# A change to a kernel

A Trainium2 kernel in raw Bass. Each change is traced through the code before it is run; then its result is given, and at the end why.

## The inputs

From the reference program:

~~~python
kernel_name = 'mk_adaln_d2_jaxref_r8_e86b7f'
~~~

The reference program's inputs, by name, type and shape:

~~~text
L0_attn_x: float32 [8, 1024, 128]
L0_attn_Wq: float32 [512, 128]
L0_attn_Wk: float32 [512, 128]
L0_attn_Wv: float32 [1024, 128]
L0_ffn_w_q: float32 [128, 2048]
L0_ffn_bn_gamma: float32 [2048]
L0_ffn_bn_beta: float32 [2048]
L0_ffn_keys: float32 [8, 32, 2, 128]
L0_ffn_down_embed: float32 [1024, 128]
L0_ffn_up_embed: float32 [1024, 128]
L0_c: float32 [8, 128]
L0_wmod: float32 [128, 768]
L1_attn_W_qkva: float32 [384, 128]
L1_attn_gamma: float32 [128]
L1_ffn_W_r: float32 [128, 128]
L1_ffn_W_k: float32 [128, 128]
L1_ffn_W_v: float32 [128, 128]
L1_ffn_mu_r: float32 [128]
L1_ffn_mu_k: float32 [128]
L1_c: float32 [8, 128]
L1_wmod: float32 [128, 768]
~~~

## The kernel

This version passes the check below. Parts that the changes do not touch are left out, as marked.

~~~python
from contextlib import ExitStack
import concourse.bass as bass
from concourse import mybir
P = 128
B, N, D = 8, 1024, 128
TB = N // P
TT = B * TB
H, R = 8, 64
G = 16
NK, TOPK = 32, 8
STEPS_LOOP = 79
LN_EPS, BN_EPS, NORM_EPS = 1e-5, 1e-5, 1e-12
HALF = N // 2
ALU = mybir.AluOpType
ACT = mybir.ActivationFunctionType
AX = mybir.AxisListType
F32 = mybir.dt.float32
F32R = mybir.dt.float32r
BF16 = mybir.dt.bfloat16
U32 = mybir.dt.uint32
def spread(ap, axis, count):
    ap = ap.unsqueeze(axis)
    shape = list(ap.shape)
    shape[axis] = count
    return ap.broadcast_to(shape)
class Chain:
    def __init__(self, eng, sem, base):
        self.eng, self.sem, self.base, self.n = eng, sem, base, 0
    def __call__(self, instruction):
        self.n += 1
        instruction.then_inc(self.sem, 1)
        self.eng.wait_ge(self.sem, self.base + self.n)
# ... lines 33 to 45 left out
def build_modulation(nc, tag, cT, wmod, mod, last_gate, ones, banks):
    with ExitStack() as ctx:
        c_sb = ctx.enter_context(nc.sbuf_tensor(f"c_sb{tag}", [P, B], F32))
        w_sb = ctx.enter_context(nc.sbuf_tensor(f"wmod_sb{tag}", [P, 6 * D], F32))
        e_sb = ctx.enter_context(nc.sbuf_tensor(f"e_sb{tag}", [P, 3, B], F32))
        scb = ctx.enter_context(nc.sbuf_tensor(f"scb{tag}", [P, B, P], F32))
        tmp = ctx.enter_context(nc.sbuf_tensor(f"gate_tmp{tag}", [P, 2, B, D], F32))
        loaded = ctx.enter_context(nc.semaphore(f"mod_loaded{tag}"))
        exp_done = ctx.enter_context(nc.semaphore(f"mod_exp{tag}"))
        silu_ready = ctx.enter_context(nc.semaphore(f"mod_silu{tag}"))
        bank_full = ctx.enter_context(nc.semaphore(f"mod_full{tag}"))
        bank_free = ctx.enter_context(nc.semaphore(f"mod_free{tag}"))
        steps = ctx.enter_context(nc.semaphore(f"mod_steps{tag}"))
        block = ctx.enter_context(nc.Block())
        @block.sync
        def _(sp):
            sp.dma_start(c_sb[:], cT).then_inc(loaded, 16)
            sp.dma_start(w_sb[:], wmod).then_inc(loaded, 16)
        @block.scalar
        def _(act):
            act.wait_ge(loaded, 32)
            nc.scalar.activation(e_sb[:, 0, :], c_sb[:], ACT.Exp, scale=-1.0).then_inc(exp_done, 1)
        @block.tensor
        def _(pe):
            pe.wait_ge(loaded, 32)
            pe.wait_ge(silu_ready, 1)
            for b in range(B):
                if b >= 2:
                    pe.wait_ge(bank_free, b - 1)
                for k in range(2):
                    mm = nc.tensor.matmul(banks[b % 2][:, k * 512:k * 512 + 384], scb[:, b, :],
                                          w_sb[:, k * 384:(k + 1) * 384], start=True, stop=True)
                mm.then_inc(bank_full, 1)
        @block.vector
        def _(dve):
            link = Chain(dve, steps, 0)
            if ones is not None:
                link(nc.vector.memset(ones[:], 1.0))
            dve.wait_ge(exp_done, 1)
            link(nc.vector.tensor_scalar(e_sb[:, 1, :], e_sb[:, 0, :], 1.0, None, ALU.add))
            link(nc.vector.reciprocal(e_sb[:, 2, :], e_sb[:, 1, :]))
            link(nc.vector.tensor_tensor(e_sb[:, 1, :], e_sb[:, 2, :], c_sb[:], ALU.mult))
            nc.vector.tensor_copy(scb[:], spread(e_sb[:, 1, :], 2, P)).then_inc(silu_ready, 1)
            for b in range(B):
                dve.wait_ge(bank_full, b + 1)
                chunks = [banks[b % 2][:, k * 512:k * 512 + 384].rearrange("p (j d) -> p j d", j=3) for k in range(2)]
                nc.vector.tensor_copy(mod[:, 0:3, b, :], chunks[0]).then_inc(steps, 1)
                nc.vector.tensor_copy(mod[:, 3:5, b, :], chunks[1][:, 0:2]).then_inc(steps, 1)
                link.n += 2
                nc.vector.tensor_copy(last_gate[:, b, :], chunks[1][:, 2]).then_inc(bank_free, 1)
            dve.wait_ge(bank_free, B)
            dve.wait_ge(steps, link.n)
            for j in (1, 4):
                link(nc.vector.tensor_scalar(mod[:, j], mod[:, j], 1.0, None, ALU.add))
            for g in (mod[:, 2], last_gate[:]):
                link(nc.vector.tensor_scalar(tmp[:, 0], g, 0.0, 2.0, ALU.is_ge, ALU.mult))
                link(nc.vector.scalar_tensor_tensor(tmp[:, 1], g, -1.0, g, ALU.mult, ALU.max))
                link(nc.vector.tensor_scalar(tmp[:, 1], tmp[:, 1], 0.25, None, ALU.max))
                link(nc.vector.scalar_tensor_tensor(g, tmp[:, 0], -1.0, tmp[:, 1], ALU.add, ALU.mult))
def build_attention(nc, x_dram, w_qk, wv, xt, mod, ident, ident_dram, half_neg, bank2, ring, obank, x_scratch):
    with ExitStack() as ctx:
        def sb(name, shape, dt=F32):
            return ctx.enter_context(nc.sbuf_tensor(name, shape, dt))
        def sem(name):
            return ctx.enter_context(nc.semaphore(name))
# ... lines 111 to 154 left out
        def iteration_uses(b, h):
            g, last = b * H + h, b == B - 1
            found = []
            if not (last and h == H - 1):
                found += [("a", g + 1, i, k) for i in range(TB) for k in range(2)]
                found += [("v", g + 1, k) for k in range(2)] + [("r", g + 1)]
            if h == H - 2 and not last:
                found += [("t", b + 1, k) for k in range(2)]
            if not (last and h >= H - 2):
                found += [("p", g + 2, k) for k in range(2)]
            return found
# ... lines 166 to 174 left out
        def located(b, kind, ahead, *rest):
            b1 = b if isinstance(b, int) else 1
            return place[(kind, (b1 + ahead if kind == "t" else b1 * H + ahead), *rest)]
        def shift(b, value, per):
            return value if isinstance(b, int) else (b - 1) * per + value
        def bank_of(at):
            return at % 2
        def filled(b, at):
            return shift(b, at // 2 + 1, per_batch // 2)
# ... lines 184 to 194 left out
        def batches(eng, body):
            body(0, True, False)
            with eng.Fori(1, B - 1) as b:
                body(b, False, False)
            body(B - 1, False, True)
        def product_at(s):
            if s >= 10:
                return 0, 0, s - 10
            return (1, 1, s - 2) if s >= 2 else (1, 0, s + 6)
        block = ctx.enter_context(nc.Block())
        @block.sync
        def _(sp):
            sp.dma_start(xt[:, 0:TB, :], x_dram[:, 0:TB, :]).then_inc(x_loaded, 16)
            sp.dma_start(w_qk_sb[:], w_qk).then_inc(w_loaded, 16)
            sp.dma_start(ident[:], ident_dram).then_inc(w_loaded, 16)
            sp.dma_start(wv_sb[:], wv).then_inc(w_loaded, 16)
            for b in range(1, B):
                sp.dma_start(xt[:, b * TB:(b + 1) * TB, :], x_dram[:, b * TB:(b + 1) * TB, :]).then_inc(x_loaded, 16)
            def max_row(g, h):
                sp.wait_ge(neg_ready, g + 2)
                for i in range(TB):
                    sp.dma_start(q_lm[h % 2][R:R + 1, i * P:(i + 1) * P].bitcast(F32), neg_max[i:i + 1, :].bitcast(F32)).then_inc(row_ready, 16)
            def body(b, first, last):
                for h in range(H):
                    if h == 1 and not first:
                        sp.wait_ge(x_ready, b)
                        sp.dma_start(x_scratch[:, bass.ds((b - 1) * TB, TB), :], xt[:, bass.ds((b - 1) * TB, TB), :]).then_inc(x_stored, 16)
                    if not (last and h == H - 1):
                        max_row(b * H + h + 1, h + 1)
            max_row(0, 0)
            batches(sp, body)
            sp.wait_ge(x_ready, B)
            sp.dma_start(x_scratch[:, (B - 1) * TB:, :], xt[:, (B - 1) * TB:, :]).then_inc(x_stored, 16)
        @block.gpsimd
        def _(pool):
            for s in primed:
                nc.gpsimd.sem_inc(s, 1)
            pool.wait_ge(consts, 5)
            def rstd(n):
                pool.wait_ge(var_ready, n)
                nc.gpsimd.tensor_tensor(stats[:, 3, :], stats[:, 2, :], half_neg[:, 0:TB], ALU.pow).then_inc(rstd_ready, 1)
            def second_k(g, h):
                pool.wait_ge(hi_ready, 6 * g + 6)
                if not (isinstance(g, int) and g < 2):
                    pool.wait_ge(st_full[3], 4 * (g - 1))
                nc.gpsimd.sem_inc(turns, 1)
                nc.gpsimd.tensor_copy(k_h1[h % 2][0:R, :], k_hl[h % 2][0:R, :].bitcast(F32)).then_inc(k2_ready, 1)
            def body(b, first, last):
                for h in range(H):
                    g = b * H + h
                    for s in range(2 * TB):
                        if s == 4 and not (last and h == H - 1):
                            second_k(g + 1, h + 1)
                        if not first and h == 2 and s == 1:
                            rstd(2 * b + 1)
                        if not last and h == 4 and s == 1:
                            rstd(2 * b + 2)
            rstd(1)
            second_k(0, 0)
            batches(pool, body)
            rstd(2 * B)
        @block.scalar
        def _(act):
            def wait_full(b, at):
                act.wait_ge(ring_full[bank_of(at)], filled(b, at))
            def turned_h(b, ahead):
                for k in range(2):
                    at = located(b, "t", ahead, k)
                    wait_full(b, at)
                    nc.scalar.activation(hT[:, k * HALF:(k + 1) * HALF], ring[bank_of(at)][:], ACT.Copy).then_inc(hT_ready, 1)
            def q_and_k(b, h):
                s = h % 2
                if not (isinstance(b, int) and b * H + h < 2):
                    act.wait_ge(st_full[3], 4 * (b * H + h - 1))
                for k in range(2):
                    cols = slice(k * HALF, (k + 1) * HALF)
                    at = located(b, "p", h, k)
                    wait_full(b, at)
                    bank = ring[bank_of(at)]
                    nc.scalar.activation(q_hh[s][0:R, cols], bank[0:R, :], ACT.Copy).then_inc(hi_ready, 1)
                    nc.scalar.activation(k_hl[s][0:R, cols], bank[R:P, :], ACT.Copy).then_inc(hi_ready, 1)
                    nc.scalar.activation(q_hh[s][R:P, cols], bank[0:R, :], ACT.Copy).then_inc(hi_ready, 1)
            def v_out(b, h):
                g = b * H + h
                if not (isinstance(b, int) and g < 2):
                    act.wait_ge(o_full[1], 4 * (g - 1))
                for k in range(2):
                    at = located(b, "v", h, k)
                    wait_full(b, at)
                    nc.scalar.activation(v_one[h % 2][:, 4 * k:4 * k + 4, 0:D], ring[bank_of(at)][:].rearrange("p (m d) -> p m d", m=4), ACT.Copy).then_inc(v_ready, 1)
            def negated_max(b, h):
                at = located(b, "r", h)
                wait_full(b, at)
                act.wait_ge(row_ready, (b * H + h) * 16 * TB + 1)
                nc.scalar.activation(neg_max[:], ring[bank_of(at)][0:TB, 0:P], ACT.Copy, scale=-1.0).then_inc(neg_ready, 1)
            def exponentials(b, h, s):
                g, half, i = b * H + h, s // TB, s % TB
                if i == 0 and not (isinstance(b, int) and g == 0):
                    act.wait_ge(o_full[1], 2 * (2 * g + half) - 2)
                act.wait_ge(st_full[s % 4], 4 * g + s // 4 + 1)
                nc.scalar.activation(probs[:, half, i, :], st[s % 4], ACT.Exp).then_inc(st_free[s % 4], 1)
            def body(b, first, last):
                for h in range(H):
                    more = not (last and h == H - 1)
                    for s in range(2 * TB):
                        exponentials(b, h, s)
                        if s == 12 and more:
                            v_out(b, h + 1)
                        if s == 13 and more:
                            negated_max(b, h + 1)
                        if s == 14 and h == H - 2 and not last:
                            turned_h(b, 1)
                    if not (last and h >= H - 2):
                        q_and_k(b, h + 2)
            act.wait_ge(consts, 5)
            turned_h(0, 0)
            q_and_k(0, 0)
            v_out(0, 0)
            negated_max(0, 0)
            q_and_k(0, 1)
            batches(act, body)
# ... lines 316 to 323 left out
            def wait_full(b, at):
                dve.wait_ge(ring_full[bank_of(at)], filled(b, at))
# ... lines 326 to 348 left out
            def tiles_of(b):
                return xt[:, bass.ds(b * TB, TB), :] if not isinstance(b, int) else xt[:, b * TB:(b + 1) * TB, :]
            def row(j, b):
                return spread(mod[:, j, bass.ds(b, 1), :].rearrange("p o d -> p (o d)"), 1, TB)
            def first_norm(link, n, b, count):
                norm_step(link, n, tiles_of(b), h_tok[:], row(1, b), row(0, b), count, h_ready)
            def second_norm(link, n, b, count):
                norm_step(link, n, tiles_of(b), tiles_of(b), row(4, b), row(3, b), count, h2_ready, (x_stored, 16 * b + 16))
            def q_and_k(b, h):
                s, g = h % 2, b * H + h
                if not (isinstance(b, int) and g < 2):
                    dve.wait_ge(st_full[3], 4 * (g - 1))
                for k in range(2):
                    cols = slice(k * HALF, (k + 1) * HALF)
                    bank = ring[bank_of(located(b, "p", h, k))]
                    dve.wait_ge(hi_ready, 6 * g + 3 * k + 3)
                    nc.vector.tensor_tensor(q_lm[s][0:R, cols], bank[0:R, :], q_hh[s][0:R, cols].bitcast(F32), ALU.subtract).then_inc(lo_ready, 1)
                    nc.vector.tensor_tensor(k_hl[s][R:P, cols], bank[R:P, :], k_hl[s][0:R, cols].bitcast(F32), ALU.subtract).then_inc(lo_ready, 1)
            def row_maxima(b, h, i):
                if i == 0 and not (isinstance(b, int) and b * H + h == 0):
                    dve.wait_ge(max_ready, b * H + h)
                for k in range(2):
                    at = located(b, "a", h, i, k)
                    wait_full(b, at)
                    nc.vector.tensor_reduce(maxes[:, i, k:k + 1], ring[bank_of(at)][:], AX.X, ALU.max).then_inc(rows_maxed, 1)
            def whole_max(b, h):
                g = b * H + h
                dve.wait_ge(rows_maxed, (g + 1) * 2 * TB + 1)
                if not (isinstance(b, int) and g == 0):
                    dve.wait_ge(neg_ready, g + 1)
                nc.vector.tensor_tensor(row_max[:], maxes[:, :, 0], maxes[:, :, 1], ALU.max).then_inc(max_ready, 1)
# ... lines 380 to 390 left out
            def residual(link, b):
                for r in range(2):
                    dve.wait_ge(o_read[r], (b + 1) * (4 * H) + 1)
                link(nc.vector.tensor_tensor(acc[:], acc[:], row(2, b), ALU.mult))
                nc.vector.tensor_tensor(tiles_of(b), tiles_of(b), acc[:], ALU.add).then_inc(x_ready, 1)
                dve.wait_ge(x_ready, b + 1)
# ... lines 397 to 450 left out
            def take(b, at):
                if at >= 2:
                    sem_, count = released(b, at - 2)
                    pe.wait_ge(sem_, count + 1)
                return ring[bank_of(at)]
            def give(at, instruction):
                instruction.then_inc(ring_full[bank_of(at)], 1)
            def turn_h(b, ahead):
                pe.wait_ge(h_ready, b + ahead + 1)
                for k in range(2):
                    at = located(b, "t", ahead, k)
                    bank = take(b, at)
                    for i in range(4):
                        mm = nc.tensor.transpose(bank[:, i * P:(i + 1) * P], h_tok[:, 4 * k + i, :], ident[:])
                    give(at, mm)
            def q_and_k(b, h, batch):
                pe.wait_ge(hT_ready, 2 * batch + 3)
                for k in range(2):
                    at = located(b, "p", h, k)
                    bank = take(b, at)
                    give(at, nc.tensor.matmul(bank[:], w_qk_sb[:, h % H, :], hT[:, k * HALF:(k + 1) * HALF], start=True, stop=True))
            def v_of(b, h):
                for k in range(2):
                    at = located(b, "v", h, k)
                    bank = take(b, at)
                    for i in range(4):
                        t = 4 * k + i
                        mm = nc.tensor.matmul(bank[:, i * D:(i + 1) * D], hT[:, t * P:(t + 1) * P], wv_sb[:, h % H, :], start=True, stop=True)
                    give(at, mm)
            def score_rows(b, h, i):
                s = h % 2
                if i == 0:
                    pe.wait_ge(lo_ready, (b * H + h) * 4 + 5)
                for k in range(2):
                    at = located(b, "a", h, i, k)
                    bank = take(b, at)
                    give(at, nc.tensor.matmul(bank[:], q_hh[s][:, i * P:(i + 1) * P], k_hl[s][:, k * HALF:(k + 1) * HALF], start=True, stop=True))
            def turn_max(b, h):
                pe.wait_ge(max_ready, b * H + h + 1)
                at = located(b, "r", h)
                bank = take(b, at)
                give(at, nc.tensor.transpose(bank[0:TB, 0:P], row_max[:], ident[:]))
            def scores(b, h, s):
                g, w, half, i = b * H + h, h % 2, s // TB, s % TB
                if s == 0:
                    pe.wait_ge(row_ready, (g + 1) * (16 * TB) + 1)
                    pe.wait_ge(k2_ready, g + 1)
                if not (isinstance(g, int) and g == 0 and s < 4):
                    pe.wait_ge(st_free[s % 4], 4 * g + s // 4 + 1)
                keys, queries = slice(i * P, (i + 1) * P), slice(half * HALF, (half + 1) * HALF)
                nc.tensor.matmul(st[s % 4], k_hl[w][:, keys], q_hh[w][:, queries], start=True, stop=False)
                nc.tensor.matmul(st[s % 4], k_h1[w][:, keys], q_lm[w][:, queries], start=False, stop=True).then_inc(st_full[s % 4], 1)
# ... lines 503 to 545 left out
def build_product_key_table(nc, a, hc, ones, half_neg, ident, banks, wide, w_eff, sim_bias, mean_col):
    ntok = TT * P
    with ExitStack() as ctx:
        def sb(name, shape, dt=F32):
            return ctx.enter_context(nc.sbuf_tensor(name, shape, dt))
        def sem(name):
            return ctx.enter_context(nc.semaphore(name))
# ... lines 553 to 580 left out
        def _(sp):
            for dst, src in ((wq_sb, "w_q"), (wqT, "w_qT"), (keysT, "keysT"), (gamma, "bn_gamma"), (beta, "bn_beta")):
                sp.dma_start(dst[:], a[src]).then_inc(loaded, 16)
        @block.gpsimd
        def _(pool):
            pool.wait_ge(var_ready, 1)
            nc.gpsimd.tensor_tensor(var[:, 2, :], var[:, 1, :], half_neg[:, 0:G], ALU.pow).then_inc(rstd_ready, 1)
        @block.vector
        def _(dve):
            link = Chain(dve, steps, 0)
            dve.wait_ge(loaded, 80)
            nc.vector.tensor_copy(beta_b[:], spread(beta[:], 2, P)).then_inc(beta_ready, 1)
            dve.wait_ge(sum_done, 1)
            nc.vector.tensor_scalar(mean_b[:], banks[0][:, 0:D], 1.0 / ntok, None, ALU.mult).then_inc(mean_ready, 1)
            dve.wait_ge(mean_ready, 1)
            for b in range(B):
                tiles = slice(b * TB, (b + 1) * TB)
                nc.vector.tensor_tensor(hc[:, tiles, :], hc[:, tiles, :], spread(mean_b[:], 1, TB), ALU.subtract).then_inc(hc_ready, 1)
            dve.wait_ge(turned, 1)
            link(nc.vector.tensor_copy(mean_col[:], banks[1][:, 0:1]))
            dve.wait_ge(gram_done, 1)
            nc.vector.tensor_scalar(cov[:], banks[0][:, 0:D], 1.0 / ntok, None, ALU.mult).then_inc(cov_ready, 1)
            for k in range(4):
                groups = slice(4 * k, 4 * k + 4)
                dve.wait_ge(wc_full, k + 1)
                nc.vector.tensor_tensor(prod[:], banks[2 + k % 2][:].rearrange("p (g d) -> p g d", g=4), wqT[:, groups, :], ALU.mult).then_inc(wc_read, 1)
                dve.wait_ge(wc_read, k + 1)
                link(nc.vector.tensor_reduce(var[:, 0, groups], prod[:], AX.X, ALU.add))
            nc.vector.tensor_scalar(var[:, 1, :], var[:, 0, :], BN_EPS, None, ALU.add).then_inc(var_ready, 1)
            dve.wait_ge(rstd_ready, 1)
            link(nc.vector.tensor_tensor(var[:, 3, :], var[:, 2, :], gamma[:], ALU.mult))
            nc.vector.tensor_tensor(keys_s[:], keysT[:], spread(var[:, 3, :], 2, NK), ALU.mult).then_inc(keys_ready, 1)
            dve.wait_ge(tables_done, 1)
            link(nc.vector.tensor_copy(w_eff[:], wide[:, 0:512]))
            dve.wait_ge(tables_done, 2)
            link(nc.vector.tensor_copy(sim_bias[:], wide[:, 512:1024]))
        @block.tensor
        def _(pe):
            for t in range(TT):
                mm = nc.tensor.matmul(banks[0][:, 0:D], ones[:], hc[:, t, :], start=(t == 0), stop=(t == TT - 1))
            mm.then_inc(sum_done, 1)
            pe.wait_ge(mean_ready, 1)
            nc.tensor.transpose(banks[1][:, 0:P], mean_b[:], ident[:]).then_inc(turned, 1)
            for t in range(TT):
                if t % TB == 0:
                    pe.wait_ge(hc_ready, t // TB + 1)
                mm = nc.tensor.matmul(banks[0][:, 0:D], hc[:, t, :], hc[:, t, :], start=(t == 0), stop=(t == TT - 1))
            mm.then_inc(gram_done, 1)
            pe.wait_ge(loaded, 80)
            pe.wait_ge(cov_ready, 1)
            for k in range(4):
                if k >= 2:
                    pe.wait_ge(wc_read, k - 1)
                for g in range(4):
                    mm = nc.tensor.matmul(banks[2 + k % 2][:, g * D:(g + 1) * D], wq_sb[:, 4 * k + g, :], cov[:], start=True, stop=True)
                mm.then_inc(wc_full, 1)
            pe.wait_ge(keys_ready, 1)
            for g in range(G):
                mm = nc.tensor.matmul(wide[:, g * NK:(g + 1) * NK], wqT[:, g, :], keys_s[:, g, :], start=True, stop=True)
            mm.then_inc(tables_done, 1)
            pe.wait_ge(beta_ready, 1)
            for g in range(G):
                mm = nc.tensor.matmul(wide[:, 512 + g * NK:512 + (g + 1) * NK], beta_b[:, g, :], keysT[:, g, :], start=True, stop=True)
            mm.then_inc(tables_done, 1)
PAIRS = TT // 2
STEPS_HOTS = 3
def build_experts(nc, a, x2, x_scratch, hc, ident, ones, banks, wide, w_eff, sim_bias, mean_col):
    with ExitStack() as ctx:
        def sb(name, shape, dt=F32):
            return ctx.enter_context(nc.sbuf_tensor(name, shape, dt))
        def sem(name):
            return ctx.enter_context(nc.semaphore(name))
        low_hot = sb("low_hot", [P, P, P], BF16)
        low_ids = sb("low_ids", [P, P, P], BF16)
        count = sb("count", [P, P])
        half_mask = sb("half_mask", [P, 2])
        mask_b = sb("mask_b", [P, 2, P], BF16)
        downT = sb("downT", [P, 1024])
        up = sb("up", [P, 8, D])
        hcT = sb("hcT", [P, 2 * P])
        hT = sb("pk_hT", [P, 2 * P])
# ... lines 662 to 677 left out
        tot = sb("tot", [P, 2, 2 * H])
        ids = sb("ids", [P, 2, P], BF16)
        rest = sb("rest", [P, P])
        parts = sb("parts", [P, 3, P], BF16)
# ... lines 682 to 685 left out
        loaded = sem("ex_loaded")
        stage_ready = sem("ex_stage")
        x_back = sem("ex_x_back")
        turns = sem("ex_turns")
# ... lines 690 to 693 left out
        hT_ready = sem("ex_hT")
        sims_full = sem("ex_sims_full")
        sims_read = sem("ex_sims_read")
        less_max = sem("ex_less_max")
        exp_done = sem("ex_exp")
        to_turn_ready = sem("ex_to_turn")
        turned = sem("ex_turned")
        ids_ready = sem("ex_ids")
        parts_ready = sem("ex_parts")
        rest_ready = sem("ex_rest")
        hots_ready = sem("ex_hots")
        g_full = sem("ex_g_full")
        g_ready = sem("ex_g_ready")
        w_full = sem("ex_w_full")
        z_ready = sem("ex_z")
        out_full = sem("ex_out_full")
        out_read = sem("ex_out_read")
        sim_bank = [banks[2], banks[3]]
        turn_bank, h_bank = banks[0], banks[1]
        block = ctx.enter_context(nc.Block())
        @block.sync
        def _(sp):
            sp.dma_start(count[:], a["count"]).then_inc(loaded, 16)
            sp.dma_start(half_mask[:], a["half_mask"]).then_inc(loaded, 16)
            sp.dma_start(downT[:], a["downT"]).then_inc(loaded, 16)
            sp.dma_start(up[:], a["up"]).then_inc(loaded, 16)
            sp.dma_start(x2[:], x_scratch).then_inc(x_back, 16)
            sp.wait_ge(x_back, 16)
        @block.scalar
        def _(act):
            def front(u):
                act.wait_ge(turned_h, u + 1)
                nc.scalar.activation(hcT[:], h_bank[:, 0:2 * P], ACT.Copy).then_inc(hT_ready, 1)
                nc.scalar.activation(hT[:], h_bank[:, 0:2 * P], ACT.Identity, bias=mean_col[:]).then_inc(hT_ready, 1)
                for q in range(2):
                    act.wait_ge(sims_full, 2 * u + q + 1)
                    nc.scalar.activation(sims[:, q].rearrange("p s h k -> p (s h k)"), sim_bank[q][:], ACT.Copy).then_inc(sims_read, 1)
                act.wait_ge(less_max, u + 1)
                nc.scalar.activation(expd[:], expd[:], ACT.Exp).then_inc(exp_done, 1)
            def turned_ids(u):
                act.wait_ge(turned, u + 1)
                nc.scalar.activation(ids[:], turn_bank[:, 0:256].rearrange("p (s t) -> p s t", s=2), ACT.Copy).then_inc(ids_ready, 1)
                nc.scalar.activation(parts[:, 0, :], turn_bank[:, 256:384], ACT.Copy).then_inc(parts_ready, 1)
                act.wait_ge(rest_ready, u + 1)
                nc.scalar.activation(parts[:, 1, :], rest[:], ACT.Copy).then_inc(parts_ready, 1)
            def activations(u):
                for k in range(2):
                    act.wait_ge(g_full, 2 * u + k + 1)
                    nc.scalar.activation(act_g[:, 4 * k:4 * k + 4, :], wide[k][:].rearrange("p (e t) -> p e t", e=4),
                                         ACT.Gelu_apprx_tanh).then_inc(g_ready, 1)
            def back(u):
                act.wait_ge(out_full, u + 1)
                nc.scalar.activation(hc[:, bass.ds(2 * u, 2), :], sim_bank[0][:, 0:256].rearrange("p (q d) -> p q d", q=2), ACT.Copy).then_inc(out_read, 1)
            act.wait_ge(loaded, 64)
            nc.scalar.sem_inc(out_read, 1)
            front(0)
            turned_ids(0)
            with act.Fori(0, PAIRS - 1) as u:
                activations(u)
                front(u + 1)
                turned_ids(u + 1)
                back(u)
            activations(PAIRS - 1)
            back(PAIRS - 1)
        @block.vector
        def _(dve):
            def front(u, base):
                link = Chain(dve, steps, base)
                dve.wait_ge(sims_read, 2 * u + 2)
                nc.vector.sem_inc(apart, 1)
                for q in range(2):
                    for s in range(2):
                        for h in range(H):
                            last = nc.vector.max(top[:, s, q, h, :], sims[:, q, s, h, :])
                link(last)
                nc.vector.sem_inc(apart, 1)
                for q in range(2):
                    for s in range(2):
                        for h in range(H):
                            last = nc.vector.max_index(top_i[:, s, q, h, :], top[:, s, q, h, :], sims[:, q, s, h, :])
                link(last)
                topv = top[:].rearrange("p s q h k -> p s (q h) k")
                nc.vector.tensor_copy(top_f[:], top_i[:].rearrange("p s q h k -> p s k (q h)")).then_inc(steps, 1)
                link.n += 1
                link(nc.vector.tensor_tensor(cand[:], spread(topv[:, 0], 3, TOPK), spread(topv[:, 1], 2, TOPK), ALU.add))
                nc.vector.sem_inc(apart, 1)
                for g in range(2 * H):
                    last = nc.vector.max(best[:, g, :], cand[:, g].rearrange("p i j -> p (i j)"))
                link(last)
                nc.vector.sem_inc(apart, 1)
                for g in range(2 * H):
                    last = nc.vector.max_index(best_i[:, g, :], best[:, g, :], cand[:, g].rearrange("p i j -> p (i j)"))
                link(last)
                nc.vector.tensor_tensor(expd[:], best[:], spread(best[:, :, 0], 2, TOPK), ALU.subtract).then_inc(less_max, 1)
                nc.vector.tensor_scalar(rank_u[:, 0], best_i[:], 3, None, ALU.logical_shift_right).then_inc(steps, 1)
                link.n += 1
                link(nc.vector.tensor_scalar(rank_u[:, 1], best_i[:], 7, None, ALU.bitwise_and))
                link(nc.vector.tensor_copy(rank_f[:].rearrange("p s (k g) -> p s k g", k=TOPK), rank_u[:].rearrange("p s g k -> p s k g")))
                link(nc.vector.tensor_tensor(hot[:], spread(rank_f[:], 2, TOPK), spread(low_ids[:, 0:TOPK, :], 1, 2), ALU.is_equal))
                hot4 = hot[:].rearrange("p s j (k g) -> p (s j) k g", k=TOPK)
                link(nc.vector.tensor_tensor(hot4, hot4, spread(top_f[:].rearrange("p s j g -> p (s j) g"), 2, TOPK), ALU.mult))
                link(nc.vector.tensor_tensor(hot[:, :, 0:4], hot[:, :, 0:4], hot[:, :, 4:8], ALU.add))
                link(nc.vector.tensor_tensor(hot[:, :, 0:2], hot[:, :, 0:2], hot[:, :, 2:4], ALU.add))
                link(nc.vector.tensor_tensor(chosen[:], hot[:, :, 0], hot[:, :, 1], ALU.add))
                link(nc.vector.scalar_tensor_tensor(chosen_u[:, 0, :], chosen[:, 0, :], float(NK), chosen[:, 1, :], ALU.mult, ALU.add))
                nc.vector.tensor_scalar(chosen_u[:, 1, :], chosen_u[:, 0, :], 127, None, ALU.bitwise_and).then_inc(steps, 1)
                link.n += 1
                link(nc.vector.tensor_scalar(chosen_u[:, 2, :], chosen_u[:, 0, :], 7, None, ALU.logical_shift_right))
                nc.vector.tensor_copy(to_turn[:, 0:2, :], chosen_u[:, 1:3, :]).then_inc(steps, 1)
                link.n += 1
                dve.wait_ge(exp_done, u + 1)
                link(nc.vector.tensor_reduce(tot[:, 0, :], expd[:], AX.X, ALU.add))
                link(nc.vector.reciprocal(tot[:, 1, :], tot[:, 0, :]))
                nc.vector.tensor_tensor(to_turn[:, 2, :].rearrange("p (k g) -> p g k", g=2 * H), expd[:],
                                        spread(tot[:, 1, :], 2, TOPK), ALU.mult).then_inc(to_turn_ready, 1)
                return link.n
            def one_hots(u, base):
                link = Chain(dve, steps, base)
                dve.wait_ge(ids_ready, u + 1)
                nc.vector.tensor_tensor(low_hot[:], spread(ids[:, 0, :], 1, P), low_ids[:], ALU.is_equal).then_inc(hots_ready, 1)
                dve.wait_ge(parts_ready, 2 * u + 1)
                nc.vector.tensor_tensor(rest[:], turn_bank[:, 256:384], parts[:, 0, :], ALU.subtract).then_inc(rest_ready, 1)
                nc.vector.tensor_tensor(high_hot[:], spread(ids[:, 1, :], 1, 8), low_ids[:, 0:8, :], ALU.is_equal).then_inc(steps, 1)
                link.n += 1
                dve.wait_ge(rest_ready, u + 1)
                dve.wait_ge(parts_ready, 2 * u + 2)
                link(nc.vector.tensor_tensor(parts[:, 2, :], rest[:], parts[:, 1, :], ALU.subtract))
                link(nc.vector.tensor_tensor(parts_m[:], spread(parts[:], 2, 2), spread(mask_b[:], 1, 3), ALU.mult))
                nc.vector.tensor_tensor(value_hot[:], spread(high_hot[:], 1, 6),
                                        spread(parts_m[:].rearrange("p s q t -> p (s q) t"), 2, 8), ALU.mult).then_inc(hots_ready, 1)
                return link.n
            def weigh(u):
                dve.wait_ge(g_ready, 2 * u + 2)
                for k in range(4):
                    dve.wait_ge(w_full, 4 * u + k + 1)
                    tok = slice(32 * k, 32 * k + 32)
                    w = wide[k // 2][:, 512 * (k % 2):512 * (k % 2) + 512].rearrange("p (t q e) -> p q e t", q=2, e=8)
                    for q in range(2):
                        nc.vector.tensor_tensor(z[:, :, q, tok], w[:, q], act_g[:].rearrange("p e (q t) -> p e q t", q=2)[:, :, q, tok],
                                                ALU.mult).then_inc(z_ready, 1)
            dve.wait_ge(loaded, 64)
            nc.vector.tensor_copy(low_ids[:], spread(count[:], 2, P)).then_inc(consts, 1)
            nc.vector.tensor_copy(mask_b[:], spread(half_mask[:], 2, P)).then_inc(consts, 1)
            dve.wait_ge(consts, 2)
            n_front = front(0, 0)
            n_all = n_front + STEPS_HOTS
            with dve.Fori(0, PAIRS - 1) as u:
                base = u * n_all + n_front
                n = one_hots(u, base)
                assert n == STEPS_HOTS, n
                assert front(u + 1, base + n) == n_front
                weigh(u)
            one_hots(PAIRS - 1, (PAIRS - 1) * n_all + n_front)
            weigh(PAIRS - 1)
        @block.tensor
        def _(pe):
            def front(u):
                again = not isinstance(u, int)
                for q in range(2):
                    if not again:
                        src = hc[:, 2 * u + q, :]
                    else:
                        src = hc_stage[:, q, :]
                    mm = nc.tensor.transpose(h_bank[:, q * P:(q + 1) * P], src, ident[:])
                mm.then_inc(turned_h, 1)
                pe.wait_ge(hT_ready, 2 * u + 1)
                if again:
                    pe.wait_ge(out_read, u)
                for q in range(2):
                    nc.tensor.matmul(sim_bank[q][:], hcT[:, q * P:(q + 1) * P], w_eff[:], start=True, stop=False)
                    nc.tensor.matmul(sim_bank[q][:], ones[0:1, :], sim_bias[0:1, :], start=False, stop=True).then_inc(sims_full, 1)
            def activations(u):
                pe.wait_ge(hT_ready, 2 * u + 2)
                for k in range(2):
                    for e in range(4):
                        col = (4 * k + e) * P
                        mm = nc.tensor.matmul(wide[k][:, e * 2 * P:(e + 1) * 2 * P], downT[:, col:col + P], hT[:], start=True, stop=True)
                    mm.then_inc(g_full, 1)
            def turn(u):
                pe.wait_ge(to_turn_ready, u + 1)
                for s in range(3):
                    mm = nc.tensor.transpose(turn_bank[:, s * P:(s + 1) * P], to_turn[:, s, :], ident[:])
                mm.then_inc(turned, 1)
            def expert_weights(u):
                pe.wait_ge(hots_ready, 2 * u + 2)
                pe.wait_ge(g_ready, 2 * u + 2)
                for t in range(P):
                    col = 512 * (t // 32 % 2) + 16 * (t % 32)
                    for part in range(3):
                        mm = nc.tensor.matmul(wide[t // 64][:, col:col + 16], low_hot[:, :, t],
                                              value_hot[:, 2 * part:2 * part + 2, :, t].rearrange("p q e -> p (q e)"),
                                              start=(part == 0), stop=(part == 2))
                    if t % 32 == 31:
                        mm.then_inc(w_full, 1)
            def combine(u):
                pe.wait_ge(z_ready, 8 * u + 8)
                pe.wait_ge(sims_read, 2 * min(u + 2, PAIRS) if isinstance(u, int) else 2 * u + 4)
                for q in range(2):
                    for e in range(8):
                        mm = nc.tensor.matmul(sim_bank[0][:, q * D:(q + 1) * D], z[:, e, q, :], up[:, e, :], start=(e == 0), stop=(e == 7))
                mm.then_inc(out_full, 1)
            pe.wait_ge(loaded, 64)
            front(0)
            turn(0)
            with pe.Fori(0, PAIRS - 1) as u:
                activations(u)
                pe.wait_ge(stage_ready, u + 1)
                front(u + 1)
                expert_weights(u)
                turn(u + 1)
                combine(u)
            activations(PAIRS - 1)
            expert_weights(PAIRS - 1)
            combine(PAIRS - 1)
        @block.gpsimd
        def _(pool):
            with pool.Fori(0, PAIRS - 1) as u:
                pool.wait_ge(turned_h, u + 1)
                nc.gpsimd.sem_inc(turns, 1)
                nc.gpsimd.tensor_copy(hc_stage[:], hc[:, bass.ds(2 * u + 2, 2), :]).then_inc(stage_ready, 1)
STEPS_SCAN = 24
def build_second_layer(nc, a, xt, hc, gate0, mod, gate1, ident, half_neg, ring, obank, wide, out):
    with ExitStack() as ctx:
        def sb(name, shape, dt=F32):
            return ctx.enter_context(nc.sbuf_tensor(name, shape, dt))
        def sem(name):
            return ctx.enter_context(nc.semaphore(name))
        w_qkva = sb("w_qkva", [P, 3 * D])
        w_rkv = sb("w_rkv", [P, 3, D])
        cols = sb("cols", [P, 4])
        centred = sb("l1_centred", [P, TB, D])
        stats = sb("l1_stats", [P, 4, TB])
        norms = sb("norms", [P, 4, TB])
        half_pos = sb("half_pos", [P, TB])
        h_tok = sb("l1_h", [P, TB, D])
# ... lines 929 to 960 left out
        def _(sp):
            sp.dma_start(w_qkva[:], a["w_qkva"]).then_inc(loaded, 16)
            sp.dma_start(w_rkv[:], a["w_rkv"]).then_inc(loaded, 16)
            sp.dma_start(cols[:, 0:3], a["cols"]).then_inc(loaded, 16)
            with sp.Fori(0, B) as b:
                sp.wait_ge(x_ready, b + 1)
                sp.dma_start(out[:, bass.ds(b * TB, TB), :], xt[:, bass.ds(b * TB, TB), :]).then_inc(stored, 16)
            sp.wait_ge(stored, 16 * B)
        @block.gpsimd
        def _(pool):
            pool.wait_ge(consts, 3)
            with pool.Fori(0, B) as b:
                pool.wait_ge(var_ready, 3 * b + 1)
                nc.gpsimd.tensor_tensor(stats[:, 3, :], stats[:, 2, :], half_neg[:, 0:TB], ALU.pow).then_inc(rstd_ready, 1)
                pool.wait_ge(var_ready, 3 * b + 2)
                nc.gpsimd.tensor_tensor(norms[:, 1, :], norms[:, 0, :], half_pos[:], ALU.pow).then_inc(rstd_ready, 1)
                pool.wait_ge(var_ready, 3 * b + 3)
                nc.gpsimd.tensor_tensor(stats[:, 3, :], stats[:, 2, :], half_neg[:, 0:TB], ALU.pow).then_inc(rstd_ready, 1)
                pool.wait_ge(rk_ready, 4 * b + 4)
                nc.gpsimd.tensor_tensor(kact[:], kact[:], kact[:], ALU.mult).then_inc(kact_ready, 1)
        @block.scalar
        def _(act):
            act.wait_ge(consts, 3)
            with act.Fori(0, B) as b:
                for k in range(2):
                    half = slice(k * HALF, (k + 1) * HALF)
                    act.wait_ge(turned, 4 * b + k + 1)
                    nc.scalar.activation(xnT[:, half], ring[k][:], ACT.Copy, scale=cols[:, 3:4]).then_inc(hT_ready, 1)
                for k in range(2):
                    half = slice(k * HALF, (k + 1) * HALF)
                    act.wait_ge(qkva_full, 2 * b + k + 1)
                    nc.scalar.activation(decay[:, half], obank[k][:], ACT.Sigmoid).then_inc(decay_ready, 1)
                for k in range(2):
                    act.wait_ge(turned, 4 * b + k + 3)
                    nc.scalar.activation(shifted[:, 1 + k * HALF:1 + (k + 1) * HALF], ring[k][:], ACT.Copy).then_inc(hT_ready, 1)
                for k in range(2):
                    half = slice(k * HALF, (k + 1) * HALF)
                    act.wait_ge(rk_full, 2 * b + k + 1)
                    nc.scalar.activation(kact[:, half], wide[1][:, half], ACT.Relu).then_inc(rk_ready, 1)
                    nc.scalar.activation(rgate[:, half], wide[0][:, half], ACT.Sigmoid).then_inc(rk_ready, 1)
        @block.vector
        def _(dve):
            nc.vector.memset(half_pos[:], 0.5).then_inc(consts, 1)
            nc.vector.memset(shifted[:, 0:1], 0.0).then_inc(consts, 1)
            dve.wait_ge(loaded, 48)
            nc.vector.tensor_scalar(cols[:, 3:4], cols[:, 0:1], float(D) ** 0.5, None, ALU.mult).then_inc(consts, 1)
            with dve.Fori(0, B) as b:
                link = Chain(dve, steps, b * STEPS_SCAN)
                xb = xt[:, bass.ds(b * TB, TB), :]
                def row(m):
                    return spread(m[:, bass.ds(b, 1), :].rearrange("p o d -> p (o d)"), 1, TB)
                link(nc.vector.tensor_tensor(centred[:], hc[:, bass.ds(b * TB, TB), :], row(gate0), ALU.mult))
                link(nc.vector.tensor_tensor(xb, xb, centred[:], ALU.add))
                nc.vector.sem_inc(apart, 1)
                link(layernorm(nc, dve, link, xb, centred[:], stats, h_tok[:], row(mod[:, 1]), row(mod[:, 0]), var_ready, rstd_ready, 3 * b + 1))
                link(nc.vector.tensor_tensor(centred[:], h_tok[:], h_tok[:], ALU.mult))
                nc.vector.tensor_reduce(norms[:, 0, :], centred[:], AX.X, ALU.add).then_inc(var_ready, 1)
                dve.wait_ge(rstd_ready, 3 * b + 2)
                link(nc.vector.tensor_scalar(norms[:, 2, :], norms[:, 1, :], NORM_EPS, None, ALU.max))
                link(nc.vector.reciprocal(norms[:, 3, :], norms[:, 2, :]))
                nc.vector.tensor_tensor(h_tok[:], h_tok[:], spread(norms[:, 3, :], 2, D), ALU.mult).then_inc(h_ready, 1)
                for k in range(2):
                    half = slice(k * HALF, (k + 1) * HALF)
                    dve.wait_ge(decay_ready, 2 * b + k + 1)
                    link(nc.vector.tensor_tensor_scan(y[:, half], decay[:, half], wide[1][:, half], 0.0 if k == 0 else y[:, HALF - 1:HALF], ALU.mult, ALU.add))
                for k in range(2):
                    half = slice(k * HALF, (k + 1) * HALF)
                    nc.vector.tensor_tensor(y[:, half], y[:, half], wide[0][:, half], ALU.mult).then_inc(y_ready, 1)
                for k in range(2):
                    tiles = slice(4 * k, 4 * k + 4)
                    dve.wait_ge(back_full, 4 * b + k + 1)
                    nc.vector.tensor_tensor(centred[:, tiles, :], ring[k][:].rearrange("p (t d) -> p t d", t=4), row(mod[:, 2])[:, tiles, :], ALU.mult).then_inc(back_read, 1)
                dve.wait_ge(back_read, 4 * b + 2)
                link(nc.vector.tensor_tensor(xb, xb, centred[:], ALU.add))
                nc.vector.sem_inc(apart, 1)
                layernorm(nc, dve, link, xb, centred[:], stats, h_tok[:], row(mod[:, 4]), row(mod[:, 3]), var_ready, rstd_ready, 3 * b + 3).then_inc(h_ready, 1)
                dve.wait_ge(hT_ready, 4 * b + 4)
                link(nc.vector.tensor_tensor(diff[:], shifted[:, 1:], shifted[:, 0:N], ALU.subtract))
                for i in range(2):
                    nc.vector.scalar_tensor_tensor(mixed[i][:], diff[:], cols[:, 1 + i:2 + i], shifted[:, 0:N], ALU.mult, ALU.add).then_inc(mixed_ready, 1)
                for k in range(2):
                    half = slice(k * HALF, (k + 1) * HALF)
                    dve.wait_ge(v_full, 2 * b + k + 1)
                    nc.vector.tensor_tensor(rgate[:, half], rgate[:, half], obank[k][:], ALU.mult).then_inc(rv_ready, 1)
                for k in range(2):
                    tiles = slice(4 * k, 4 * k + 4)
                    dve.wait_ge(back_full, 4 * b + k + 3)
                    nc.vector.tensor_tensor(centred[:, tiles, :], ring[k][:].rearrange("p (t d) -> p t d", t=4), row(gate1)[:, tiles, :], ALU.mult).then_inc(back_read, 1)
                dve.wait_ge(back_read, 4 * b + 4)
                nc.vector.tensor_tensor(xb, xb, centred[:], ALU.add).then_inc(x_ready, 1)
                dve.wait_ge(x_ready, b + 1)
                assert link.n == STEPS_SCAN, link.n
        @block.tensor
        def _(pe):
            pe.wait_ge(loaded, 48)
            with pe.Fori(0, B) as b:
                def turn(n):
                    for k in range(2):
                        for i in range(4):
                            mm = nc.tensor.transpose(ring[k][:, i * P:(i + 1) * P], h_tok[:, 4 * k + i, :], ident[:])
                        mm.then_inc(turned, 1)
                def turn_back(src, ready, n):
                    for k in range(2):
                        pe.wait_ge(ready, 2 * b + k + 1)
                        for i in range(4):
                            t = 4 * k + i
                            mm = nc.tensor.transpose(ring[k][:, i * P:(i + 1) * P], src[:, t * P:(t + 1) * P], ident[:])
                        mm.then_inc(back_full, 1)
                pe.wait_ge(h_ready, 2 * b + 1)
                turn(0)
                for k in range(2):
                    half = slice(k * HALF, (k + 1) * HALF)
                    pe.wait_ge(hT_ready, 4 * b + k + 1)
                    for j, bank in enumerate((wide[0][:, half], wide[1][:, half], obank[k][:])):
                        mm = nc.tensor.matmul(bank, w_qkva[:, j * D:(j + 1) * D], xnT[:, half], start=True, stop=True)
                    mm.then_inc(qkva_full, 1)
                turn_back(y, y_ready, 0)
                pe.wait_ge(h_ready, 2 * b + 2)
                turn(1)
                pe.wait_ge(mixed_ready, 2 * b + 2)
                for k in range(2):
                    half = slice(k * HALF, (k + 1) * HALF)
                    for i in range(2):
                        mm = nc.tensor.matmul(wide[i][:, half], w_rkv[:, i, :], mixed[i][:, half], start=True, stop=True)
                    mm.then_inc(rk_full, 1)
                pe.wait_ge(kact_ready, b + 1)
                for k in range(2):
                    half = slice(k * HALF, (k + 1) * HALF)
                    nc.tensor.matmul(obank[k][:], w_rkv[:, 2, :], kact[:, half], start=True, stop=True).then_inc(v_full, 1)
                turn_back(rgate, rv_ready, 1)
def build(nc, args, out):
    with ExitStack() as ctx:
        def sb(name, shape, dt=F32):
            return ctx.enter_context(nc.sbuf_tensor(name, shape, dt))
        bank2 = [ctx.enter_context(nc.psum_tensor(f"bank2_{i}", [P, N], F32)) for i in range(2)]
        ring = [ctx.enter_context(nc.psum_tensor(f"ring{i}", [P, 512], F32)) for i in range(2)]
        obank = [ctx.enter_context(nc.psum_tensor(f"obank{i}", [P, 512], F32)) for i in range(2)]
# ... lines 1098 to 1106 left out
        with nc.sbuf_tensor("mod0", [P, 5, B, D], F32) as mod:
# ... lines 1108 to 1117 left out
def kernel(**inputs):
# ... lines 1119 to 1123 left out
    lay = {
# ... lines 1125 to 1142 left out
        "half_mask": np.tile(np.kron(np.eye(2, dtype=np.float32), np.ones((8, 1), np.float32)), (8, 1)),
# ... lines 1144 to 1147 left out
    for name, v in lay.items():
        v = np.ascontiguousarray(v)
        arrays[f"in_{name}"] = v
        args[name] = nc.dram_tensor(f"in_{name}", v.shape, mybir.dt.from_np(v.dtype), kind="ExternalInput").ap()
    out = nc.dram_tensor("out_x", (128, 64, 128), mybir.dt.float32, kind="ExternalOutput").ap()
# ... lines 1153 to 1156 left out
~~~

## The check

Each version is built for the chip and then run in the instruction-level simulator with its race detector on. The run must end, and the outputs must be finite and agree with the reference within bounds. A version can fail by a data race, a semaphore race, a deadlock, NaN or inf, wrong values, a read of memory that it has not written, or a refusal by the build. The simulator fills memory that was never written with NaN and refuses most reads of bytes that still belong to an earlier tile.

## Change 1, to the kernel above

~~~diff
--- before.py
+++ after.py
@@ -728,6 +728,7 @@
                 for q in range(2):
                     act.wait_ge(sims_full, 2 * u + q + 1)
                     nc.scalar.activation(sims[:, q].rearrange("p s h k -> p (s h k)"), sim_bank[q][:], ACT.Copy).then_inc(sims_read, 1)
+            def exponentials(u):
                 act.wait_ge(less_max, u + 1)
                 nc.scalar.activation(expd[:], expd[:], ACT.Exp).then_inc(exp_done, 1)
             def turned_ids(u):
@@ -743,17 +744,24 @@
                                          ACT.Gelu_apprx_tanh).then_inc(g_ready, 1)
             def back(u):
                 act.wait_ge(out_full, u + 1)
-                nc.scalar.activation(hc[:, bass.ds(2 * u, 2), :], sim_bank[0][:, 0:256].rearrange("p (q d) -> p q d", q=2), ACT.Copy).then_inc(out_read, 1)
+                nc.scalar.activation(hc[:, bass.ds(2 * u, 2), :], turn_bank[:, 0:256].rearrange("p (q d) -> p q d", q=2), ACT.Copy).then_inc(out_read, 1)
             act.wait_ge(loaded, 64)
             nc.scalar.sem_inc(out_read, 1)
             front(0)
+            exponentials(0)
             turned_ids(0)
-            with act.Fori(0, PAIRS - 1) as u:
-                activations(u)
-                front(u + 1)
+            activations(0)
+            front(1)
+            with act.Fori(0, PAIRS - 2) as u:
+                exponentials(u + 1)
                 turned_ids(u + 1)
+                activations(u + 1)
+                front(u + 2)
                 back(u)
+            exponentials(PAIRS - 1)
+            turned_ids(PAIRS - 1)
             activations(PAIRS - 1)
+            back(PAIRS - 2)
             back(PAIRS - 1)
         @block.vector
         def _(dve):
@@ -810,9 +818,9 @@
             def one_hots(u, base):
                 link = Chain(dve, steps, base)
                 dve.wait_ge(ids_ready, u + 1)
-                nc.vector.tensor_tensor(low_hot[:], spread(ids[:, 0, :], 1, P), low_ids[:], ALU.is_equal).then_inc(hots_ready, 1)
                 dve.wait_ge(parts_ready, 2 * u + 1)
                 nc.vector.tensor_tensor(rest[:], turn_bank[:, 256:384], parts[:, 0, :], ALU.subtract).then_inc(rest_ready, 1)
+                nc.vector.tensor_tensor(low_hot[:], spread(ids[:, 0, :], 1, P), low_ids[:], ALU.is_equal).then_inc(hots_ready, 1)
                 nc.vector.tensor_tensor(high_hot[:], spread(ids[:, 1, :], 1, 8), low_ids[:, 0:8, :], ALU.is_equal).then_inc(steps, 1)
                 link.n += 1
                 dve.wait_ge(rest_ready, u + 1)
@@ -857,8 +865,8 @@
                     mm = nc.tensor.transpose(h_bank[:, q * P:(q + 1) * P], src, ident[:])
                 mm.then_inc(turned_h, 1)
                 pe.wait_ge(hT_ready, 2 * u + 1)
-                if again:
-                    pe.wait_ge(out_read, u)
+                if not (isinstance(u, int) and u == 0):
+                    pe.wait_ge(sims_read, 2 * u)
                 for q in range(2):
                     nc.tensor.matmul(sim_bank[q][:], hcT[:, q * P:(q + 1) * P], w_eff[:], start=True, stop=False)
                     nc.tensor.matmul(sim_bank[q][:], ones[0:1, :], sim_bias[0:1, :], start=False, stop=True).then_inc(sims_full, 1)
@@ -871,6 +879,8 @@
                     mm.then_inc(g_full, 1)
             def turn(u):
                 pe.wait_ge(to_turn_ready, u + 1)
+                if not (isinstance(u, int) and u == 0):
+                    pe.wait_ge(out_read, u)
                 for s in range(3):
                     mm = nc.tensor.transpose(turn_bank[:, s * P:(s + 1) * P], to_turn[:, s, :], ident[:])
                 mm.then_inc(turned, 1)
@@ -887,27 +897,37 @@
                         mm.then_inc(w_full, 1)
             def combine(u):
                 pe.wait_ge(z_ready, 8 * u + 8)
-                pe.wait_ge(sims_read, 2 * min(u + 2, PAIRS) if isinstance(u, int) else 2 * u + 4)
+                if not (isinstance(u, int) and u == PAIRS - 1):
+                    pe.wait_ge(parts_ready, 2 * u + 3)
+                    pe.wait_ge(rest_ready, u + 2)
+                else:
+                    pe.wait_ge(out_read, u + 1)
                 for q in range(2):
                     for e in range(8):
-                        mm = nc.tensor.matmul(sim_bank[0][:, q * D:(q + 1) * D], z[:, e, q, :], up[:, e, :], start=(e == 0), stop=(e == 7))
+                        mm = nc.tensor.matmul(h_bank[:, 256 + q * D:256 + (q + 1) * D], z[:, e, q, :], up[:, e, :], start=(e == 0), stop=(e == 7))
                 mm.then_inc(out_full, 1)
             pe.wait_ge(loaded, 64)
             front(0)
             turn(0)
-            with pe.Fori(0, PAIRS - 1) as u:
-                activations(u)
-                pe.wait_ge(stage_ready, u + 1)
-                front(u + 1)
+            activations(0)
+            front(1)
+            with pe.Fori(0, PAIRS - 2) as u:
                 expert_weights(u)
                 turn(u + 1)
+                pe.wait_ge(z_ready, 8 * u + 8)
+                activations(u + 1)
+                pe.wait_ge(stage_ready, u + 1)
+                front(u + 2)
                 combine(u)
+            expert_weights(PAIRS - 2)
+            turn(PAIRS - 1)
+            combine(PAIRS - 2)
             activations(PAIRS - 1)
             expert_weights(PAIRS - 1)
             combine(PAIRS - 1)
         @block.gpsimd
         def _(pool):
-            with pool.Fori(0, PAIRS - 1) as u:
+            with pool.Fori(1, PAIRS - 1) as u:
                 pool.wait_ge(turned_h, u + 1)
                 nc.gpsimd.sem_inc(turns, 1)
                 nc.gpsimd.tensor_copy(hc_stage[:], hc[:, bass.ds(2 * u + 2, 2), :]).then_inc(stage_ready, 1)
~~~

### Trace

1. The hunks, in diff order.
 - ACT: `exponentials(u)` is split out of `front(u)`.
 - ACT `back(u)` now reads `turn_bank[:, 0:256]` instead of `sim_bank[0][:, 0:256]`. The ACT loop is skewed: `activations(0)`, `front(1)`, then `PAIRS - 2` trips.
 - DVE `one_hots`: `rest` (reads `turn_bank`) moves ahead of `low_hot`.
 - PE `front`: the wait on `out_read` becomes `sims_read >= 2u`.
 - PE `turn`: new wait `out_read >= u`.
 - PE `combine`: waits become `parts_ready >= 2u+3` and `rest_ready >= u+2` (last: `out_read >= u+1`). The destination becomes `h_bank[:, 256 + q * D:256 + (q + 1) * D]`.
 - PE loop is skewed, with a `z_ready` wait before `activations(u + 1)`.
 - Pool loop starts at 1.
 The aliases are `turn_bank, h_bank = banks[0], banks[1]`. How `banks` is made is left out; four distinct entries of 512 fp32 columns are assumed, as their uses suggest.

2. ACT/DVE buffer `sims`: can `front(u+2)` overwrite it while DVE still reads? ACT passes `exponentials(u+1)` first, which waits `less_max >= u+2`. DVE issues that subtraction after `link(last)` of every `max_index` in `front(u+1)`. For u=0, `less_max` 2 implies pair 1's sims are consumed before pair 2's copies. In the prologue, `less_max` 1 precedes `front(1)`. Closed.

3. `sim_bank`: PE `front(2)` waits `sims_read >= 4`, which is ACT's four copies for pairs 0 and 1. `front(1)` waits 2. `combine` no longer uses these banks, so dropping `out_read` there loses nothing. Closed.

4. Pool staging: the first trip u=1 waits `turned_h >= 2` and copies `hc[4:6]`, giving `stage_ready` 1. PE at loop u=0 waits `stage_ready >= 1` and `front(2)` reads `hc_stage`. `front(1)` is called with an int and reads `hc` directly. The second Pool trip waits `turned_h >= 3`, so `front(2)`'s transposes have completed. The last trip, u = 30 for `PAIRS` = 32, copies `hc[62:64]`, and `front(31)` waits 30 of the 30 increments. Closed.

5. `wide`, `act_g`, `z` and the one-hot tables. `activations(u+1)` overwrites `wide` after `z_ready >= 8u+8`, so `weigh(u)` is over; ACT's rewrite of `act_g` follows `g_full`, hence the same wait. `weigh(u+1)` writes `z` only after `w_full` from `expert_weights(u+1)`, issued behind `combine(u)`. The Trainium skill's TensorE page says matmuls complete in program order, so this holds. `low_hot` of the next pair follows `weigh(u)`, which waited `w_full >= 4u+4`. `hT` is reread by `activations(u+1)` before PE raises `turned_h` for `front(u+2)`. Closed.

6. Can the loops deadlock? At u=0, `expert_weights(0)` needs `hots_ready` 2 and `g_ready` 2, both from work already issued. `turn(1)` needs `to_turn_ready` 2 (DVE `front(1)`, with `sims_read` 4 and `exp_done` 2 from ACT) and `out_read` 1, which is the initial `sem_inc`. `z_ready` 8 comes from `weigh(0)`. `combine(0)` needs `parts_ready` 3 and `rest_ready` 2: ACT `turned_ids(1)` raises the first, then DVE subtracts, then ACT continues. ACT's `front(2)` is served by PE before `combine(0)`, and `back(0)` is last.
 In a middle trip, u=10, `turn(11)` needs `out_read` 11, reached by 1 + `back(0..9)`. At the tail, `combine(30)` needs `parts_ready` 63 and `rest_ready` 32. `combine(31)` needs `out_read` 32 = 1 + `back(0..30)`; `back(30)` follows ACT's `activations(31)`, which PE issues earlier. No cycle.

7. The `turn_bank` reads. `back(u)` waits `out_full >= u+1`. `turn(u+2)` waits `out_read >= u+2`, which needs `back(u)`. DVE's `rest` for u+1 completed before `combine(u)`. So `back` collides with nothing in `banks[0]`.

8. Does `back` read what `combine` wrote? `combine(0)` writes `banks[1]` columns 256..511. `back(0)` reads `banks[0]` columns 0..255, whose latest writer is `turn(1)`: the transposed low and high ids of pair 1. The expert output is never read, and `hc[:, 0:2]` receives ids. The second layer adds `hc * gate0` into `xb`, so the result would be finite and wrong on every schedule.

9. Is the new write into `h_bank` ordered against its readers? ACT `front(u+2)` does two reads of `h_bank[:, 0:2 * P]`: `hcT` (`hT_ready` 2u+5), then `hT` (`hT_ready` 2u+6). On `hT_ready`, PE `front(u+2)` waits only `pe.wait_ge(hT_ready, 2 * u + 1)` with its own u, hence 2u+5. It then issues four sim matmuls and enters `combine(u)`.
 For u=0: `hT_ready >= 5` covers `hcT` of pair 2, not `hT` of pair 2 (the sixth increment). The next waits are `z_ready >= 8` (already met), `parts_ready >= 3` and `rest_ready >= 2`. ACT raised `parts_ready` 3 in `turned_ids(1)`, ahead of its `front(2)`. DVE raises `rest_ready` 2 in `one_hots(1)`, which waits on `ids_ready` 2 and `parts_ready` 3 only. None follows the `hT` read.
 The first wait for 6 in `hT_ready` is in `activations(2)`, after `combine(0)`.

10. Do disjoint columns save it? The read covers 0..255 and the write 256..511, in one 2 KiB bank and all four quadrants. The Trainium skill's PSUM page says a TensorE write and a ScalarE read in one bank and quadrant collide even at disjoint columns, and must be guarded by bank. The sim matmuls between them delay `combine` but order nothing against ACT. The waits in `combine` on `parts_ready` and `rest_ready` guard the other bank, `turn_bank`. The pair is unordered in every trip of the loop. In the tail, `combine(30)` follows `turn(31)`, which transitively follows ACT's `exponentials(31)`, hence the last `hT` read.

11. Weighing. Two faults exist. The unordered PSUM bank access occurs from trip 0, and the race detector would meet it during the run. The wrong source bank in `back` is certain but shows only when outputs are compared at the end. The residual doubt is whether the detector orders by time or by bytes alone, which would leave wrong values. The forecast is a PSUM bank race between `combine(0)` on PE and the `hT` activation on ACT.

Verdict before the run: it fails with a data race (chance of passing: 2 in 100).

### Result

The version failed with a data race.

~~~text
PsumBankConflict: PSUM bank conflict (core 0): PE WRITE(ring1) and the earlier Activation READ(ring1) both use PSUM bank 5, partitions 0-31, and nothing orders them: the earlier instruction is Activation instruction #1639 and engine PE is only synchronized with Activation instructions through #1638.
Prior Instruction I-10389 : ACT Activation out=[dt.float32@pk_hT_set:[[256, 128], [1, 256]]] in=[dt.float32@ring1_set:[[512, 128], [1, 256]], dt.float32@mean_col_set:[[1, 128], [1, 1]], 1, 0] func=ActivationFunctionType.Identity  update:S[ex_hT]++1
Current Instruction I-11295 :  PE Matmult wait:S[ex_rest]>=R[PE_tmp_11250] out=[dt.float32@ring1_set+256:[[512, 128], [1, 128]]] in=[dt.float32@up_set:[[1024, 128], [1, 128]], dt.float32@z_set:[[2048, 128], [1, 128]]] start_tensor_calc=True stop_tensor_calc=False tile_size=(128, 128) tile_position=(0, 0) 
~~~

## Trying a fix

Steps 9 and 10 found it: PE's write to ring1+256, PSUM bank 5, is `combine` in `h_bank`; Activation #1639, writing `pk_hT`, is the unordered `hT` read. Redirecting `combine` to `turn_bank`, which its waits guard and `back` reads, also cures step 8; another wait would not.

~~~diff
--- before.py
+++ after.py
@@ -905,5 +905,5 @@
                 for q in range(2):
                     for e in range(8):
-                        mm = nc.tensor.matmul(h_bank[:, 256 + q * D:256 + (q + 1) * D], z[:, e, q, :], up[:, e, :], start=(e == 0), stop=(e == 7))
+                        mm = nc.tensor.matmul(turn_bank[:, q * D:(q + 1) * D], z[:, e, q, :], up[:, e, :], start=(e == 0), stop=(e == 7))
                 mm.then_inc(out_full, 1)
             pe.wait_ge(loaded, 64)
~~~

`parts_ready >= 2u+3` covers ACT's `ids` and `parts` reads of pair u+1, and `rest_ready >= u+2` covers DVE's read. `turn(u+2)` then waits for `out_read` u+2, hence `back(u)`, and `combine(31)` waits for 32, hence `back(30)`. No count changes, and the `h_bank` write is gone. The risk is an overlap elsewhere in the skewed loops that the early stop hid; the recounted buffers show none. Chance of passing: 93 in 100.

The patched version passed the check.

The pass confirms that the bank fault is gone and that the check finds no other fault behind it. Outputs agree with the reference, so `back` now reads what `combine` wrote; the patched version was not run on a chip. The patch cures both faults with the change's own waits and adds none. It gives up nothing of the change. "The `h_bank` write is gone" holds for `combine` only: `front` still transposes into `h_bank`.

## Why change 1 failed

The deciding rule is on the Trainium skill's PSUM page: guard by bank × quadrant, because disjoint columns still collide. Before the change `combine` wrote `sim_bank[0]` after `sims_read` 2u+4. ACT raises that count behind its `hT` read, and only `front`'s transposes wrote `h_bank`.

On a chip an overlap raises `PSUM_COLLISION` and can corrupt data. Four sim matmuls lie between, so actual overlap depends on timing (not run). The failing version's `back` would still copy ids, not results.

The trace in hindsight. The forecast was right. Steps 9 and 10 hold and decided the case: the first found the missing increment of `hT_ready`, the second supplied the rule on disjoint columns.

The result settles step 11's doubt about the detector: it reports two unordered accesses to one bank although they share no byte. Step 1 assumed what `banks` holds, its construction being left out; the message confirms that `h_bank` is ring1. That `turn_bank` is a different bank still rests on the left-out lines; the patched version's pass agrees with it.

Step 8's second fault, `back` reading `turn_bank` while `combine` writes `h_bank`, was not reached by the failing run.

To carry over. When a matmul output moves into spare columns of a PSUM bank, list every access that another engine makes to that bank in the quadrants written, at whatever columns, and check that each is ordered before or after the write. Where two reads raise one semaphore, a wait that counts only the first does not cover the second. Check too that the consumer's read moved to the same bank.
